# A change to a kernel

A Trainium2 kernel in raw Bass. Each change is traced through the code before it is run; then its result is given, and at the end why.

## The inputs

From the reference program:

~~~python
kernel_name = 'mk_adaln_attn_ffn_d1_seqx_r4_6756a5'
~~~

The reference program's inputs, by name, type and shape:

~~~text
x: float32 [64, 64, 512]
itok_B_0_7: int32 [64]
fside_8xS_0: float32 [8, 64]
itok_B_1_198: int32 [64]
L0_cond_weights: float32 [8, 64, 64]
L0_attn_Wq: float32 [512, 512]
L0_attn_Wk: float32 [512, 512]
L0_attn_Wv: float32 [512, 512]
L0_attn_Wo: float32 [512, 512]
L0_cond2_weights: float32 [200, 64, 64]
L0_ffn_w_up: float32 [1024, 512]
L0_ffn_w_down: float32 [512, 1024]
~~~

## The kernel

This version passes the check below. Parts that the changes do not touch are left out, as marked.

~~~python
from contextlib import ExitStack
import concourse.bass as bass
from concourse import mybir
ALU = mybir.AluOpType
ACT = mybir.ActivationFunctionType
AX = mybir.AxisListType
F32 = mybir.dt.float32
F32R = mybir.dt.float32r
BF16 = mybir.dt.bfloat16
I32 = mybir.dt.int32
RADD = bass.bass_isa.ReduceOp.add
P = 128
B, T, D = 64, 64, 512
H, DH = 16, 32
FF = 1024
NPAIR = B // 2
KC = D // P
FC = FF // P
HC = P // DH
GT = 2 * P
AHEAD = 4
MAGIC = 12582912.0
QB = 127.0
# ... lines 24 to 26 left out
def adaln_attn_ffn(nc, x, idx1, bias_table, idx2, w1, wqT, wkT, wvT, woT, w2, upT, downT, cst, out):
    ctx = ExitStack()
    with ctx:
        def sb(name, shape, dt=F32):
            return ctx.enter_context(nc.sbuf_tensor(name, shape, dt))
        def sem(name):
            return ctx.enter_context(nc.semaphore(name))
        names = ["wk", "wq", "wv", "wo"]
        w_hi = {n: sb(f"{n}_hi", [P, KC, D], F32R) for n in names}
        w_lo = {n: sb(f"{n}_lo", [P, KC, D], F32R) for n in names}
        up_w = sb("up_w", [P, KC, FF], BF16)
        down_w = sb("down_w", [P, FC, D], BF16)
        cst_sb = sb("cst_sb", [P, N_CST])
        alibi = cst_sb[:, 0:H * T].rearrange("p (h k) -> p h k", h=H)
        had = cst_sb[:, H * T:H * T + P]
# ... lines 42 to 48 stand in the diff
        x_in = sb("x_in", [P, 2, D])
        w1_in = sb("w1_in", [P, 2, T])
        bias_in = sb("bias_in", [P, 2, P])
        x_res = sb("x_res", [P, 2, D])
        w2_in = sb("w2_in", [P, 2, T])
        h_sum = sb("h_sum", [P, 2, KC, P])
        h_hi = sb("h_hi", [P, 2, KC, GT], F32R)
        h_lo = sb("h_lo", [P, 2, KC, GT], F32R)
        kT = sb("kT", [P, 2, KC, GT])
        qT = sb("qT", [P, 2, KC, GT])
        v_kd = sb("v_kd", [P, 4, 2, KC // 2, P])
        k_bd = sb("k_bd", [P, 2, KC, 2, P])
        s = sb("s", [P, 2, H, T])
        srow = sb("srow", [P, 3, H])
        pT = sb("pT", [P, 2, KC, P])
        oT_hi = sb("oT_hi", [P, KC, P], F32R)
        oT_lo = sb("oT_lo", [P, KC, P], F32R)
# ... lines 66 to 73 stand in the diff
        sq_hi = sb("sq_hi", [P, FC, P], F32R)
        sq_lo = sb("sq_lo", [P, FC, P], F32R)
        hid = sb("hid", [P, 2, FC, P])
        hid_odd = sb("hid_odd", [P, FC // 2, P])
# ... lines 78 to 83 stand in the diff
        wsum = sb("wsum", [P, 2, 6])
# ... lines 85 to 90 stand in the diff
        s_cst = sem("s_cst")
        p_alibi = sem("p_alibi")
# ... lines 93 to 99 stand in the diff
        s_wlo = sem("s_wlo")
        s_fraw = [sem(f"s_fraw{i}") for i in range(2)]
        a_fsum = sem("a_fsum")
# ... lines 103 to 114 left out
        s_s = sem("s_s")
        s_pt = sem("s_pt")
        s_pv = sem("s_pv")
# ... lines 118 to 124 stand in the diff
        s_scale = sem("s_scale")
        s_down = sem("s_down")
        a_hhi = sem("a_hhi")
        a_qk = sem("a_qk")
        a_v = sem("a_v")
        a_exp = sem("a_exp")
        a_pt = sem("a_pt")
# ... lines 132 to 138 stand in the diff
        a_odd = sem("a_odd")
        d_h = sem("d_h")
        d_hadr = sem("d_hadr")
        d_alibi = sem("d_alibi")
        d_max = sem("d_max")
# ... lines 144 to 155 stand in the diff
        d_fly = sem("d_fly")
        d_colmax = sem("d_colmax")
        d_max2 = sem("d_max2")
# ... lines 159 to 165 left out
        d_g = sem("d_g")
        d_out = sem("d_out")
        d_hlo1 = sem("d_hlo1")
# ... lines 169 to 175 stand in the diff
        def pair(p):
            return 0 <= p < NPAIR
        def jobs_done(c, n):
            return N_JOBS + min(4 * c + n + 1, LAST_JOB)
        def next_group(c):
            return 4 * c < LAST_JOB
        def ring(c, n):
            return bank[2 + (7 * c + n) % 2]
        def cond_out(ps):
            return ps[:, :].rearrange("p (e n) -> p e n", e=2)[:, :, 0:KC * T].rearrange("p e (m t) -> p e m t", m=KC)
        def h_out(c):
            return cond_out((ps67, ps45)[c % 2] if c < AHEAD else ps01)
        pv_out = ps67[:, :].rearrange("p (b n) -> p b n", b=2)[:, :, 0:2 * P].rearrange("p b (a t) -> p b a t", a=KC // 2)
# ... lines 189 to 194 left out
        def ffn_half(n, half):
            return (up_w, down_w)[n][:].rearrange("p a b -> p (a b)")[:, half * HALF:(half + 1) * HALF]
        def butterflies(eng, src, dst, st, done):
# ... lines 198 to 200 left out
            for n, op in enumerate((ALU.add, ALU.subtract)):
# ... lines 202 to 204 left out
        STAGES = {"wk": [(k_bd, 0, KC)], "wq": [(s, 0, KC)], "wv": [(v_kd, 0, KC)], "wo": [(x1, 0, 2), (gT, 2, 3), (gT2, 3, 4)]}
        def part(w, k0, k1):
            return w[:, k0:k1, :].rearrange("p a b -> p (a b)")
        JOBS = [("wk", m) for m in range(KC)] + [("wq", m) for m in range(KC)]
# ... lines 209 to 213 left out
        def load_w1_bias(eng, sl, index):
            for e, b in enumerate(index):
                r = slice(e * T, e * T + T)
                eng.dma_start(w1_in[r, sl, :], w1[bass.ds(b, 1)].rearrange("a c d -> (a c) d")).then_inc(s_cin1[sl], 16)
                eng.dma_start(bias_in[:, sl, r], bias_table[bass.ds(b, 1), :].broadcast_to([P, T])).then_inc(s_cin1[sl], 16)
# ... lines 219 to 224 left out
        def _(sp):
# ... lines 226 to 255 left out
            for c in range(N_STEP):
                if pair(c + 6):
                    load_cond1(c + 6, c + 5)
                if pair(c - 3):
                    sp.wait_ge(d_out, c - 2)
# ... lines 261 to 264 left out
            sp.wait_ge(s_stored[0], 16 * (NPAIR // 2))
            sp.wait_ge(s_stored[1], 16 * (NPAIR // 2))
        @block.tensor
        def _(pe):
            def condition(dst, tokens, w):
                for m in range(KC):
                    for e in range(2):
                        r = slice(e * T, e * T + T)
                        for f in range(2):
                            n = m * P + f * T
                            mm = pe.matmul(dst[f * T:f * T + T, e, m, :], tokens[r, n:n + T], w[r, :], start=True, stop=True)
                return mm
            def cond1(c):
                condition(h_out(c), x_in[:, c % 2, :], w1_in[:, c % 2, :]).then_inc(s_h, 1)
            def split_product(dst, lhs, rhs):
                parts = [(0, 0), (0, 1), (1, 0)]
                for k in range(KC):
                    for n, (a, b) in enumerate(parts):
                        mm = pe.matmul(dst, lhs(a, k), rhs(b, k), start=(k == 0 and n == 0),
                                       stop=(k == KC - 1 and n == 2))
                return mm
# ... lines 286 to 290 left out
            def keep_clock(n, bf, dst=bank[0]):
                for _ in range(n):
                    pe.matmul(dst, bf[:, 0:P], bf[:, 0:512], start=True, stop=True)
            def scores(c):
                pe.wait_ge(a_qk, N_JOBS + 8 * (c // 2))
                pe.wait_ge(a_kbd, c + 1)
                for m in range(KC):
                    for r in range(2):
                        rows = slice(r * T, r * T + T)
                        for e in range(2):
                            t0 = (c % 2) * P + e * T
                            dst = bank[r][e * T:e * T + T, :].rearrange("q (a h b k) -> q a b h k", a=2, h=2, b=2)
                            mm = pe.matmul(dst[:, m // 2, m % 2], qT[rows, (c // 2) % 2, m, t0:t0 + T],
                                           k_bd[rows, c % 2, m, :, e * T:e * T + T], start=True, stop=True)
                        if m == KC - 1:
                            mm.then_inc(s_s, 1)
            def qk(c, n):
                job = 4 * c + n
                if job % N_JOBS == 0:
                    pe.wait_ge(p_hlo, c + 4)
                if n == 0 and c >= 3:
# ... lines 312 to 329 stand in the diff
                              lambda b, k: w[b][:, k, :]).then_inc(s_v, 1)
            def w_total(n):
                pe.wait_ge(s_cst, 16)
                pe.wait_ge(s_fsum, 3 * n + 1)
                pe.matmul(ps_total, wsum[:, n, 5:6].broadcast_to([P, P]), had[:, 0:1], start=True, stop=True).then_inc(s_ftotal, 1)
            def turn_p(c, r):
                if r == 0 and pair(c + AHEAD):
                    pe.wait_ge(d_h, c + AHEAD + 1)
                pe.wait_ge(p_pn, 2 * c + r + 1)
                for m in range(KC):
                    j = 8 * r + 2 * m
                    mm = pe.transpose(bank[r][:, m * P:(m + 1) * P],
                                      s[:, c % 2, j:j + 2, :].rearrange("p h k -> p (h k)"), ident)
# ... lines 343 to 349 stand in the diff
                        n = a * P + e * T
                        for j in range(HC):
                            d = slice(j * DH, j * DH + DH)
                            for b in range(2):
                                rows = slice(b * T, b * T + T)
                                mm = pe.matmul(bank[6 + b][d, n:n + T], v_kd[rows, c % 4, e, a, d],
                                               pT[rows, j // 2, 2 * a + j % 2, e * T:e * T + T], start=True, stop=True)
                mm.then_inc(s_pv, 1)
            def o_product(c):
                if c == 0:
                    pe.wait_ge(s_wlo, 4)
                pe.wait_ge(d_olo, c + 1)
# ... lines 362 to 368 stand in the diff
            def cond2(c):
# ... lines 370 to 389 stand in the diff
                if f == 0:
                    pe.wait_ge(s_fready, 2)
                for m in range(4 * half, 4 * half + 4):
                    for k in range(KC):
                        mm = pe.matmul(ps45[:, m * P:(m + 1) * P], up_w[:, k, m * P:(m + 1) * P], q1T[:, k, :],
                                       start=(k == 0), stop=(k == KC - 1))
                mm.then_inc(s_up, 1)
            def hadamard2(f, half):
                if f == 0:
                    pe.wait_ge(d_hadr, 1)
                pe.wait_ge(d_sqlo, 2 * f + half + 1)
                for part in (sq_hi, sq_lo):
                    mm = pe.matmul(bank[4 + half], had_r[:, :], part[:, 4 * half:4 * half + 4, :].rearrange("p a b -> p (a b)"),
                                   start=part is sq_hi, stop=part is sq_lo)
                mm.then_inc(s_f2, 1)
            def turn_max(f):
                pe.wait_ge(d_colmax, f + 1)
                pe.transpose(ps_max, hid_max[:, :], ident).then_inc(s_maxt, 1)
            def spread_scale(f):
                pe.wait_ge(d_scale2, f + 1)
                pe.matmul(ps_scale, sc2[:, f % 2, 4:5].broadcast_to([P, P]), ident, start=True, stop=True).then_inc(s_scale, 1)
            def down(f):
                if f == 0:
                    pe.wait_ge(s_fready, 4)
# ... lines 414 to 421 stand in the diff
                    pe.wait_ge(d_out, f - 1)
                for k in range(FC):
# ... lines 424 to 430 stand in the diff
            def next_cond1(c):
                pe.wait_ge(s_cin1[c % 2], (c // 2 + 3) * 80)
                pe.wait_ge(d_h, c + AHEAD)
                pe.wait_ge(d_alibi, 2 * c + 2)
                cond1(c + AHEAD)
            def first_job():
                for n, (w, h) in enumerate(((w_hi, h_hi), (w_lo, h_hi), (w_hi, h_lo))):
# ... lines 438 to 440 left out
                    for k in range(KC):
                        mm = pe.matmul(bank[2][:, 0:GT], w["wk"][:, k, 0:P], h[:, 0, k, :], start=(n == 0 and k == 0),
                                       stop=(n == 2 and k == KC - 1))
# ... lines 444 to 450 stand in the diff
            for job in range(1, 8):
                if job % KC == 0:
                    pe.wait_ge(s_wlo, job // KC + 1)
                if job >= 2:
                    pe.wait_ge(a_qk, job - 1)
                qk_job(0, job, bank[2 + job % 2])
                if job >= 6:
                    first_cond1(job - 4)
            for c in range(N_STEP):
# ... lines 460 to 467 left out
                if c == NPAIR + 2:
                    keep_clock(10, up_w[:, 0, :])
                if pair(c - 3):
                    down(c - 3)
                if c == NPAIR + 1:
                    keep_clock(6, up_w[:, 0, :])
                if c == 1:
                    qk(1, 0)
                if pair(c - 1):
                    o_product(c - 1)
# ... lines 478 to 521 stand in the diff
                rows = src.rearrange("(k p) n -> p k n", p=P)
                for t, k0, k1 in STAGES[name]:
                    act.dma_start(flat(t).rearrange("p (k n) -> p k n", k=k1 - k0), rows[:, k0:k1, :]).then_inc(s_wraw[name], 16)
            def split_w(name):
                act.wait_ge(s_wraw[name], 16 * len(STAGES[name]))
                for t, k0, k1 in STAGES[name]:
                    ins = act.activation(part(w_hi[name], k0, k1), flat(t), ACT.Copy)
                ins.then_inc(a_whi, 1)
            def copy_hi(c):
                act.wait_ge(d_h, c + 1)
                act.activation(h_hi[:, (c // 2) % 2, :, (c % 2) * P:(c % 2) * P + P], h_sum[:, c % 2],
                               ACT.Copy).then_inc(a_hhi, 1)
            def copy_qk(count, group, job, src):
                act.wait_ge(s_qk, count)
                name, m = JOBS[job]
                act.activation((kT if name == "wk" else qT)[:, group % 2, m, :], src[:, 0:GT], ACT.Copy).then_inc(a_qk, 1)
            def copy_next_qk(c, n):
                job = 4 * c + n
                copy_qk(N_JOBS + job + 1, 1 + job // N_JOBS, job % N_JOBS, ring(c, (QK0, QK1, QK2, QK3)[n]))
            def copy_v(c):
                act.wait_ge(s_v, c + 1)
                blocks = ring(c, VAL).rearrange("t (a b n) -> t a b n", b=2, n=P)
                for e in range(2):
                    for b in range(2):
                        ins = act.activation(v_kd[b * T:b * T + T, c % 4, e], blocks[e * T:e * T + T, :, b, :], ACT.Copy)
                ins.then_inc(a_v, 1)
            def spread_k(c):
                act.wait_ge(a_qk, N_JOBS * (c // 2) + KC)
                t = slice((c % 2) * P, (c % 2) * P + P)
                for h in range(2):
                    ins = act.activation(k_bd[:, c % 2, :, h, :], kT[:, (c // 2) % 2, :, t], ACT.Copy, scale=slot_mask[:, h:h + 1])
                ins.then_inc(a_kbd, 1)
            def exp(c, half):
                act.wait_ge(d_max, 2 * c + half + 1)
                for j in range(8 * half, 8 * half + 8):
                    ins = act.activation(s[:, c % 2, j, :], s[:, c % 2, j, :], ACT.Exp, bias=srow[:, 0, j:j + 1], scale=-1.0,
                                         accum_out=srow[:, 1, j:j + 1])
                ins.then_inc(a_exp, 1)
            def copy_pt(c, r):
                act.wait_ge(s_pt, 2 * c + r + 1)
                act.activation(pT[:, r].rearrange("p a b -> p (a b)"), bank[r], ACT.Copy).then_inc(a_pt, 1)
            def copy_o(c):
                act.wait_ge(s_pv, c + 1)
# ... lines 565 to 574 stand in the diff
                act.wait_ge(s_up, 2 * f + half + 1)
                act.activation(half_of(sq, half), bank[4 + half], ACT.Relu).then_inc(a_relu, 1)
            def square(f, half):
                act.wait_ge(a_relu, 2 * f + half + 1)
                act.activation(half_of(sq, half), half_of(sq, half), ACT.Square).then_inc(a_sq, 1)
            def square_hi(f, half):
                act.wait_ge(a_sq, 2 * f + half + 1)
                act.activation(half_of(sq_hi, half), half_of(sq, half), ACT.Copy).then_inc(a_sqhi, 1)
            def copy_odd(f, half):
                act.wait_ge(s_f2, 2 * f + half + 1)
                odd = ps_f2[:, 4 * half:4 * half + 4].rearrange("p (a two) t -> p a two t", two=2)[:, :, 1]
                act.activation(hid_odd[:, 2 * half:2 * half + 2, :], odd, ACT.Copy).then_inc(a_odd, 1)
# ... lines 587 to 589 left out
            def w_round(n, half):
                act.wait_ge(s_fsum, 3 * n + 3)
                st = ffn_stage(n, half)
# ... lines 593 to 599 stand in the diff
            act.wait_ge(s_cin1[1], 80)
            load_w("wq", wqT)
            load_w("wv", wvT)
# ... lines 603 to 606 left out
            copy_qk(1, 0, 0, bank[2])
# ... lines 608 to 610 left out
            for job in range(1, 4):
                copy_qk(job + 1, 0, job, bank[2 + job % 2])
            act.wait_ge(s_mask, 1)
            act.wait_ge(s_wlo, 1)
            spread_k(0)
            for job in range(4, 8):
                copy_qk(job + 1, 0, job, bank[2 + job % 2])
                if job == 6:
                    copy_hi(2)
            copy_hi(3)
# ... lines 621 to 626 stand in the diff
                    relu(c - 2, 0)
                    square(c - 2, 0)
                    relu(c - 2, 1)
# ... lines 630 to 634 left out
                if pair(c):
                    exp(c, 0)
# ... lines 637 to 671 stand in the diff
                if c == 1:
# ... lines 673 to 679 stand in the diff
                    dve.tensor_copy(part(w_hi[name], k0, k1), flat(t)).then_inc(d_whi, 1)
            def lo_part(name, hi_done, count):
                dve.wait_ge(hi_done, count)
                for t, k0, k1 in STAGES[name]:
                    ins = dve.tensor_tensor(part(w_lo[name], k0, k1), flat(t), part(w_hi[name], k0, k1).bitcast(F32), ALU.subtract)
                ins.then_inc(s_wlo, 1)
            def w_abs_sum(n, half):
                dve.wait_ge(s_fraw[half], 16 * (n + 1))
                dve.tensor_reduce(wsum[:, n, half:half + 1], ffn_stage(n, half), AX.X, ALU.add,
                                  apply_absolute_value=True).then_inc(d_fsum, 1)
            def add_bias(c):
                dve.wait_ge(s_h, c + 1)
                b = bias_in[:, c % 2, :].rearrange("p (e t) -> p e t", e=2).unsqueeze(2).broadcast_to([P, 2, KC, T])
                dve.tensor_tensor(by_batch(h_sum[:, c % 2]), h_out(c), b, ALU.add).then_inc(d_h, 1)
            def w_total(n):
                dve.wait_ge((d_fsum, a_fsum)[n], 2)
                dve.tensor_tensor(wsum[:, n, 5:6], wsum[:, n, 0:1], wsum[:, n, 1:2], ALU.add).then_inc(s_fsum, 1)
            def w_scale(n):
                dve.wait_ge(s_ftotal, n + 1)
                dve.tensor_scalar(wsum[:, n, 3:4], ps_total, 1.0 / (D * FF), EPS, ALU.mult, ALU.max).then_inc(s_fsum, 1)
                dve.wait_ge(s_fsum, 3 * n + 2)
                dve.reciprocal(wsum[:, n, 4:5], wsum[:, n, 3:4]).then_inc(s_fsum, 1)
            def clip_low(n, half):
                dve.wait_ge(a_fround, 2 * n + half + 1)
                dve.tensor_scalar(ffn_half(n, half), ffn_stage(n, half), MAGIC, -1.0, ALU.subtract, ALU.max).then_inc(s_fclip, 1)
# ... lines 705 to 709 left out
            def add_alibi(c, half):
                hs = slice(8 * half, 8 * half + 8)
                dve.wait_ge(s_s, 2 * c + half + 1)
                dve.scalar_tensor_tensor(s[:, c % 2, hs, :].rearrange("p h k -> p (h k)"), bank[half], -DH ** -0.5,
                                         alibi[:, hs, :].rearrange("p h k -> p (h k)"), ALU.mult, ALU.subtract).then_inc(d_alibi, 1)
            def row_max(c, half):
                hs = slice(8 * half, 8 * half + 8)
                dve.wait_ge(d_alibi, 2 * c + half + 1)
                dve.tensor_reduce(srow[:, 0, hs], s[:, c % 2, hs, :], AX.X, ALU.min).then_inc(d_max, 1)
            def exp_recip(c, half):
                hs = slice(8 * half, 8 * half + 8)
                dve.wait_ge(a_exp, 2 * c + half + 1)
                dve.reciprocal(srow[:, 2, hs], srow[:, 1, hs]).then_inc(d_recip, 1)
            def split_o(c):
                dve.wait_ge(a_ohi, c + 1)
                dve.tensor_tensor(by_bank(oT_lo[:]), pv_out, by_bank(oT_hi[:].bitcast(F32)), ALU.subtract).then_inc(d_olo, 1)
            def add_x(c):
                dve.wait_ge(s_wo, c + 1)
                dve.wait_ge(s_cin2[c % 2], (c - c % 2) * 24 + 48)
# ... lines 729 to 737 stand in the diff
            def invert1(f):
                dve.wait_ge(d_lim1, f + 1)
                dve.reciprocal(sc1[:, f % 2, 2:3], sc1[:, f % 2, 1:2]).then_inc(d_inv1, 1)
            def scale1(f):
                dve.wait_ge(d_inv1, f + 1)
                dve.tensor_scalar(sc1[:, f % 2, 3:4], sc1[:, f % 2, 2:3], QB, D ** -0.5, ALU.mult, ALU.mult).then_inc(d_scale1, 1)
            def back1(f):
                dve.tensor_scalar(sc1[:, f % 2, 4:5], sc1[:, f % 2, 1:2], wsum[:, 0, 3:4], 1.0 / QB, ALU.mult, ALU.mult).then_inc(d_back1, 1)
            def fold1(f):
# ... lines 747 to 759 stand in the diff
                dve.tensor_tensor(sq_lo[:, ms, :], sq[:, ms, :], sq_hi[:, ms, :].bitcast(F32),
                                  ALU.subtract).then_inc(d_sqlo, 1)
            def fly0(f, half):
# ... lines 763 to 766 left out
                for n, op in enumerate((ALU.add, ALU.subtract)):
# ... lines 768 to 774 left out
            def col_max(f):
                dve.wait_ge(d_fly, 8 * f + 8)
                dve.tensor_reduce(hid_max[:, :], hid[:, 0].rearrange("p m t -> p t m"), AX.X, ALU.max,
                                  apply_absolute_value=True).then_inc(d_colmax, 1)
            def max2(f):
                dve.wait_ge(s_maxt, f + 1)
                dve.tensor_reduce(sc2[:, f % 2, 0:1], ps_max, AX.X, ALU.max).then_inc(d_max2, 1)
            def limit2(f):
                dve.wait_ge(d_fold1, f + 1)
                dve.wait_ge(d_max2, f + 1)
                dve.tensor_scalar(sc2[:, f % 2, 2:3], sc2[:, f % 2, 0:1], sc2[:, f % 2, 1:2], EPS, ALU.mult, ALU.max).then_inc(d_lim2, 1)
            def invert2(f):
                dve.wait_ge(d_lim2, f + 1)
                dve.reciprocal(sc2[:, f % 2, 3:4], sc2[:, f % 2, 2:3]).then_inc(d_inv2, 1)
            def scale2(f):
                dve.wait_ge(d_inv2, f + 1)
                dve.tensor_scalar(sc2[:, f % 2, 4:5], sc2[:, f % 2, 3:4], sc2[:, f % 2, 1:2], QB, ALU.mult, ALU.mult).then_inc(d_scale2, 1)
            def back2(f):
                dve.tensor_scalar(sc2[:, f % 2, 5:6], sc2[:, f % 2, 2:3], wsum[:, 1, 3:4], 1.0 / QB, ALU.mult, ALU.mult).then_inc(d_back2, 1)
            def apply_scale2(f):
                dve.wait_ge(s_scale, f + 1)
                dve.tensor_tensor(hid[:, 1], hid[:, 0], ps_scale.unsqueeze(1).broadcast_to([P, FC, P]), ALU.mult).then_inc(d_scaled, 1)
            def round2(f):
                dve.wait_ge(d_scaled, f + 1)
                dve.tensor_scalar(q2, hid[:, 1], MAGIC, MAGIC, ALU.add, ALU.subtract).then_inc(d_round2, 1)
            def clip2(f):
                dve.wait_ge(d_round2, f + 1)
                dve.tensor_scalar(q2T[:], q2, QB, -QB, ALU.min, ALU.max).then_inc(d_q2t, 1)
            def add_out(f):
                sl = f % 2
                dve.wait_ge(s_down, f + 1)
                dve.wait_ge(d_back2, f + 1)
                if f >= 2:
                    dve.wait_ge(s_stored[sl], (f - sl) * 8)
                dve.scalar_tensor_tensor(out_sb[:, sl, :], ring(f + 3, DOWN), sc2[:, sl, 5:6], x1[:, sl, :],
                                         ALU.mult, ALU.add).then_inc(d_out, 1)
# ... lines 811 to 814 left out
            dve.wait_ge(a_hhi, 2)
            dve.tensor_tensor(h_lo[:, 0, :, P:GT], h_sum[:, 1], h_hi[:, 0, :, P:GT].bitcast(F32), ALU.subtract).then_inc(d_hlo1, 1)
# ... lines 817 to 823 stand in the diff
                dve.wait_ge(p_hlo, 2)
                if c == 3:
                    dve.wait_ge(d_hlo1, 1)
                add_bias(c)
            w_total(0)
# ... lines 829 to 860 stand in the diff
                    dve.wait_ge(d_g, 2)
# ... lines 862 to 874 stand in the diff
                    dve.wait_ge(p_hlo, c + 3)
                    add_bias(c + AHEAD)
# ... lines 877 to 908 stand in the diff
                    hi_part("wo")
                    lo_part("wo", d_whi, 4)
# ... lines 911 to 916 left out
        def _(pool):
            def split_lo(c, count=1):
                pool.wait_ge(a_hhi, c + 1)
                dst = (slice(None), (c // 2) % 2, slice(None), slice((c % 2) * P, (c % 2) * P + P))
                pool.tensor_tensor(h_lo[dst], h_sum[:, c % 2], h_hi[dst].bitcast(F32), ALU.subtract).then_inc(p_hlo, count)
            def normalize(c, half):
                hs = slice(8 * half, 8 * half + 8)
                pool.wait_ge(d_recip, 2 * c + half + 1)
                pool.tensor_tensor(s[:, c % 2, hs, :], s[:, c % 2, hs, :], srow[:, 2, hs].unsqueeze(2).broadcast_to([P, 8, T]),
                                   ALU.mult).then_inc(p_pn, 1)
            split_lo(0, 2)
            pool.wait_ge(s_cst, 16)
            pool.tensor_tensor(slot_mask[:, :], head_mask[:, 0:2], head_mask[:, 2:4], ALU.add).then_inc(s_mask, 1)
# ... lines 930 to 937 left out
            def turn_g(f):
                pool.wait_ge(a_g, f + 1)
# ... lines 940 to 948 stand in the diff
                if pair(c + AHEAD):
                    split_lo(c + AHEAD)
# ... lines 951 to 953 left out
def _constants():
# ... lines 955 to 957 left out
    bias = np.where(k <= q, 1.0, 0.0)[:, None, :] * slopes[None, :, None] * (k - q)[:, None, :]
    bias = np.where((k <= q)[:, None, :], bias, -1e30).reshape(P, H * T)
    had = np.ones((1, 1))
    while had.shape[0] < P:
        had = np.block([[had, had], [had, -had]])
    mask = (np.arange(P)[:, None] // DH == np.arange(HC)[None, :])
    return np.concatenate([bias, had, np.eye(P), mask], axis=1).astype(np.float32)
def kernel(**inputs):
# ... lines 966 to 974 left out
    for name in _ORDER:
        a = _np.asarray(inputs[name])
        if name == "x":
            a = a.reshape(B * T, D)
# ... lines 979 to 982 left out
    o = nc.dram_tensor("out_0_dram", (B * T, D), F32, kind="ExternalOutput").ap()
    adaln_attn_ffn(nc, *args, o)
    r = _run(nc, [arrays], core_ids=[0])
    return r.results[0]["out_0_dram"].reshape(B, T, D)
~~~

## The check

Each version is built for the chip and then run in the instruction-level simulator with its race detector on. The run must end, and the outputs must be finite and agree with the reference within bounds. A version can fail by a data race, a semaphore race, a deadlock, NaN or inf, wrong values, a read of memory that it has not written, or a refusal by the build. The simulator fills memory that was never written with NaN and refuses most reads of bytes that still belong to an earlier tile.

## Change 1, to the kernel above

~~~diff
--- before.py
+++ after.py
@@ -42,7 +42,6 @@
         ident = cst_sb[:, H * T + P:H * T + 2 * P]
         head_mask = cst_sb[:, H * T + 2 * P:]
         slot_mask = sb("slot_mask", [P, 2])
-        ident_bf = sb("ident_bf", [P, P], BF16)
         had_r = sb("had_r", [P, P], F32R)
         idx_sb = sb("idx_sb", [1, 2 * B], I32)
         first_act = sb("first_act", [P, 1])
@@ -66,8 +65,10 @@
         x1 = sb("x1", [P, 2, D])
         gT = sb("gT", [P, KC, P])
         gT2 = sb("gT2", [P, KC, P])
-        y1 = sb("y1", [P, D])
-        q1 = sb("q1", [P, D], BF16)
+        g_hi = sb("g_hi", [P, KC, P], F32R)
+        g_lo = sb("g_lo", [P, KC, P], F32R)
+        y_max = sb("y_max", [P, P])
+        q1 = sb("q1", [P, KC, P], BF16)
         q1T = sb("q1T", [P, KC, P], BF16)
         late = sb("late", [P, HALF])
         sq = late[:, 0:FF].rearrange("p (m t) -> p m t", m=FC)
@@ -78,6 +79,7 @@
         hid_max = sb("hid_max", [P, P])
         q2 = hid_odd[:].rearrange("p m t -> p (m t)").bitcast(BF16).rearrange("p (m t) -> p m t", m=FC)
         q2T = sb("q2T", [P, FC, P], BF16)
+        zeros = q2T[:].rearrange("p m t -> p (m t)")
         out_sb = late[:, FF:HALF].rearrange("p (s n) -> p s n", s=2)
         sc1 = sb("sc1", [P, 2, 6])
         sc2 = sb("sc2", [P, 2, 6])
@@ -85,6 +87,7 @@
         ps01, ps23, ps45, ps67 = [ctx.enter_context(nc.psum_tensor(f"bank{i}{i + 1}", [P, 1024], F32)) for i in (0, 2, 4, 6)]
         bank = [ps[:, n * 512:n * 512 + 512] for ps in (ps01, ps23, ps45, ps67) for n in range(2)]
         ps_max, ps_scale, ps_total = bank[5][:, 0:P], bank[5][:, P:2 * P], bank[5][:, 2 * P:2 * P + 1]
+        ps_max1, ps_scale1 = bank[7][:, 2 * P:3 * P], bank[7][:, 3 * P:4 * P]
         ps_f2 = ps45[:, :].rearrange("p (m t) -> p m t", m=FC)
         s_idx1 = sem("s_idx1")
         s_idx2 = sem("s_idx2")
@@ -93,7 +96,6 @@
         s_alibi = sem("s_alibi")
         s_mask = sem("s_mask")
         s_zero = sem("s_zero")
-        s_identb = sem("s_identb")
         s_wraw = {n: sem(f"s_{n}_raw") for n in names}
         a_whi = sem("a_whi")
         d_whi = sem("d_whi")
@@ -118,7 +120,8 @@
         s_wo = sem("s_wo")
         s_g = sem("s_g")
         s_f1 = sem("s_f1")
-        s_q1t = sem("s_q1t")
+        s_maxt1 = sem("s_maxt1")
+        s_scale1 = sem("s_scale1")
         s_up = sem("s_up")
         s_f2 = sem("s_f2")
         s_maxt = sem("s_maxt")
@@ -132,7 +135,8 @@
         a_kbd = sem("a_kbd")
         a_ohi = sem("a_ohi")
         a_g = sem("a_g")
-        a_y1 = sem("a_y1")
+        a_ghi = sem("a_ghi")
+        a_y = sem("a_y")
         a_relu = sem("a_relu")
         a_sq = sem("a_sq")
         a_sqhi = sem("a_sqhi")
@@ -144,12 +148,14 @@
         d_recip = sem("d_recip")
         d_olo = sem("d_olo")
         d_x1 = sem("d_x1")
+        d_colmax1 = sem("d_colmax1")
         d_max1 = sem("d_max1")
         d_lim1 = sem("d_lim1")
         d_inv1 = sem("d_inv1")
         d_scale1 = sem("d_scale1")
         d_back1 = sem("d_back1")
         d_fold1 = sem("d_fold1")
+        d_scaled1 = sem("d_scaled1")
         d_q1 = sem("d_q1")
         d_q1t = sem("d_q1t")
         d_sqlo = sem("d_sqlo")
@@ -169,7 +175,8 @@
         p_hlo = sem("p_hlo")
         p_pn = sem("p_pn")
         p_g = sem("p_g")
-        DOWN, WO, QK0, VAL, QK1, QK2, QK3 = range(7)
+        p_glo = sem("p_glo")
+        DOWN, WO, QK0, QK1, VAL, QK2, QK3 = range(7)
         N_STEP = NPAIR + 3
         N_JOBS = 2 * KC
         LAST_JOB = 4 * (NPAIR - 2)
@@ -312,18 +319,23 @@
                     pe.wait_ge(d_out, c - 2)
                 elif n == 0 and c >= 1:
                     pe.wait_ge(a_qk, jobs_done(c - 1, 2))
-                if n == 1:
+                elif n == 0:
+                    pe.wait_ge(a_v, 1)
+                if n == 1 and c >= 1:
+                    pe.wait_ge(d_x1, c)
+                if n == 2:
+                    pe.wait_ge(a_qk, jobs_done(c, 1))
+                if n == 3:
                     pe.wait_ge(a_qk, jobs_done(c, 0))
-                if n == 2:
                     pe.wait_ge(a_v, c + 1)
-                if n == 3:
-                    pe.wait_ge(a_qk, jobs_done(c, 1))
                 qk_job(1 + job // N_JOBS, job % N_JOBS, ring(c, (QK0, QK1, QK2, QK3)[n]))
             def v_product(c):
                 if c == 0:
                     pe.wait_ge(s_wlo, 3)
+                elif next_group(c):
+                    pe.wait_ge(a_qk, jobs_done(c, 0))
                 else:
-                    pe.wait_ge(d_x1, c)
+                    pe.wait_ge(d_out, c - 2)
                 w, h = (w_hi["wv"], w_lo["wv"]), (h_hi, h_lo)
                 t = slice((c % 2) * P, (c % 2) * P + P)
                 split_product(ring(c, VAL), lambda a, k: h[a][:, (c // 2) % 2, k, t],
@@ -343,7 +355,8 @@
                 mm.then_inc(s_pt, 1)
             def pv(c):
                 if c >= 1:
-                    pe.wait_ge(a_y1, c)
+                    pe.wait_ge(a_y, c)
+                    pe.wait_ge(d_colmax1, c)
                 pe.wait_ge(a_pt, 2 * c + 2)
                 for a in range(KC // 2):
                     for e in range(2):
@@ -362,7 +375,7 @@
                 if next_group(c):
                     pe.wait_ge(a_qk, jobs_done(c, 3))
                 else:
-                    pe.wait_ge(d_out, c - 2)
+                    pe.wait_ge(a_v, c + 1)
                 w, o = (w_hi["wo"], w_lo["wo"]), (oT_hi, oT_lo)
                 split_product(ring(c + 1, WO), lambda a, k: o[a][:, k, :],
                               lambda b, k: w[b][:, k, :]).then_inc(s_wo, 1)
@@ -370,20 +383,20 @@
                 pe.wait_ge(d_x1, c + 1)
                 condition(cond_out(ps67), x1[:, c % 2, :], w2_in[:, c % 2, :]).then_inc(s_g, 1)
             def hadamard1(f):
-                if f == NPAIR - 1:
-                    pe.wait_ge(d_g, 4)
-                else:
-                    pe.wait_ge(p_g, 4 * f + 4)
-                for m in range(KC):
-                    mm = pe.matmul(bank[6][:, m * P:(m + 1) * P], gT[:, m, :], had, start=True, stop=True)
+                if f == 0:
+                    pe.wait_ge(d_hadr, 1)
+                pe.wait_ge(a_ghi, f + 1)
+                pe.wait_ge(p_glo, f + 1)
+                for part in (g_hi, g_lo):
+                    mm = pe.matmul(bank[6], had_r[:, :], part[:].rearrange("p a b -> p (a b)"),
+                                   start=part is g_hi, stop=part is g_lo)
                 mm.then_inc(s_f1, 1)
-            def turn_q1(f):
-                if f == 0:
-                    pe.wait_ge(s_identb, 1)
-                pe.wait_ge(d_q1, f + 1)
-                for m in range(KC):
-                    mm = pe.transpose(bank[4].bitcast(BF16)[:, m * P:(m + 1) * P], q1[:, m * P:(m + 1) * P], ident_bf[:, :])
-                mm.then_inc(s_q1t, 1)
+            def turn_max1(f):
+                pe.wait_ge(d_colmax1, f + 1)
+                pe.transpose(ps_max1, y_max[:, :], ident).then_inc(s_maxt1, 1)
+            def spread_scale1(f):
+                pe.wait_ge(d_scale1, f + 1)
+                pe.matmul(ps_scale1, sc1[:, f % 2, 3:4].broadcast_to([P, P]), ident, start=True, stop=True).then_inc(s_scale1, 1)
             def up(f, half):
                 if half == 0:
                     pe.wait_ge(d_q1t, f + 1)
@@ -414,8 +427,6 @@
                 pe.wait_ge(d_q2t, f + 1)
                 if next_group(f + 2):
                     pe.wait_ge(a_qk, jobs_done(f + 2, 2))
-                elif pair(f + 2):
-                    pe.wait_ge(a_v, f + 3)
                 elif pair(f + 1):
                     pe.wait_ge(d_x1, f + 2)
                 else:
@@ -424,7 +435,7 @@
                     mm = pe.matmul(ring(f + 3, DOWN), q2T[:, k, :], down_w[:, k, :], start=(k == 0), stop=(k == FC - 1))
                 mm.then_inc(s_down, 1)
             pe.wait_ge(s_zero, 1)
-            keep_clock(27, y1[:, :].bitcast(BF16))
+            keep_clock(27, zeros)
             def first_cond1(c):
                 pe.wait_ge(s_cin1[c % 2], 80 * (c // 2 + 1))
                 cond1(c)
@@ -444,7 +455,7 @@
                 mm.then_inc(s_qk, 1)
             first_cond1(0)
             first_cond1(1)
-            keep_clock(7, y1[:, :].bitcast(BF16), bank[3])
+            keep_clock(7, zeros, bank[3])
             pe.wait_ge(s_wlo, 1)
             pe.wait_ge(a_hhi, 2)
             first_job()
@@ -478,44 +489,47 @@
                 if pair(c - 2):
                     hadamard2(c - 2, 0)
                     hadamard2(c - 2, 1)
+                if c == 1:
+                    qk(1, 1)
+                if pair(c - 1):
+                    cond2(c - 1)
                 if next_group(c) and c != 1:
                     qk(c, 0)
-                if pair(c + AHEAD) and c > 0:
+                    qk(c, 1)
+                if pair(c + AHEAD):
                     next_cond1(c)
-                if pair(c - 1):
-                    cond2(c - 1)
                 if pair(c) and c > 0:
                     v_product(c)
-                if c == 0:
-                    next_cond1(c)
-                if next_group(c):
-                    qk(c, 1)
                 if c == 1:
                     w_total(1)
                 if c == NPAIR:
                     keep_clock(12, up_w[:, 0, :])
-                if pair(c - 1):
-                    hadamard1(c - 1)
                 if c == NPAIR + 1:
                     keep_clock(22, up_w[:, 0, :])
                 if pair(c - 2):
                     turn_max(c - 2)
-                if pair(c):
-                    turn_p(c, 0)
+                if pair(c - 1):
+                    hadamard1(c - 1)
                 if next_group(c):
                     qk(c, 2)
-                if pair(c):
-                    turn_p(c, 1)
+                if c == NPAIR:
+                    keep_clock(6, up_w[:, 0, :])
+                if pair(c - 1):
+                    turn_max1(c - 1)
+                if pair(c):
+                    turn_p(c, 0)
                 if c >= NPAIR:
                     keep_clock(5, up_w[:, 0, :])
                 if pair(c - 2):
                     spread_scale(c - 2)
+                if pair(c):
+                    turn_p(c, 1)
                 if next_group(c):
                     qk(c, 3)
+                if pair(c - 1):
+                    spread_scale1(c - 1)
                 if pair(c):
                     pv(c)
-                if pair(c - 1):
-                    turn_q1(c - 1)
         @block.scalar
         def _(act):
             def load_w(name, src):
@@ -565,10 +579,20 @@
                 act.activation(by_bank(oT_hi[:]), pv_out, ACT.Copy).then_inc(a_ohi, 1)
             def copy_g(c):
                 act.wait_ge(s_g, c + 1)
+                if c >= 1:
+                    act.wait_ge(d_q1, c)
                 act.activation(by_batch(gT[:]), cond_out(ps67), ACT.Copy).then_inc(a_g, 1)
-            def scale_y1(f):
-                act.wait_ge(d_scale1, f + 1)
-                act.activation(y1[:, :], bank[6], ACT.Copy, bias=MAGIC, scale=sc1[:, f % 2, 3:4]).then_inc(a_y1, 1)
+            def split_g(f):
+                if f == NPAIR - 1:
+                    act.wait_ge(d_g, 4)
+                else:
+                    act.wait_ge(p_g, 4 * f + 4)
+                if f >= 1:
+                    act.wait_ge(s_f1, f)
+                act.activation(g_hi[:], gT[:], ACT.Copy).then_inc(a_ghi, 1)
+            def copy_y(f):
+                act.wait_ge(s_f1, f + 1)
+                act.activation(gT[:].rearrange("p a b -> p (a b)"), bank[6], ACT.Copy).then_inc(a_y, 1)
             def half_of(t, half):
                 return t[:, 4 * half:4 * half + 4, :].rearrange("p a b -> p (a b)")
             def relu(f, half):
@@ -593,7 +617,7 @@
                 act.activation(st, st, ACT.Copy, bias=MAGIC, scale=wsum[:, n, 4:5]).then_inc(a_fround, 1)
             load_w("wk", wkT)
             act.wait_ge(s_zero, 1)
-            act.activation(first_act[:, :], y1[:, 0:1], ACT.Copy)
+            act.activation(first_act[:, :], zeros[:, 0:1], ACT.Copy)
             act.wait_ge(s_idx1, 16)
             load_w1_bias(act, 1, first_index(act, 1))
             act.wait_ge(s_cin1[0], 80)
@@ -621,6 +645,8 @@
             w_round(0, 0)
             w_round(0, 1)
             for c in range(N_STEP):
+                if pair(c + 1):
+                    spread_k(c + 1)
                 if c == 2:
                     act.wait_ge(s_fclip, 3)
                 if pair(c - 2):
@@ -637,35 +663,37 @@
                 if pair(c - 2):
                     copy_odd(c - 2, 0)
                     copy_odd(c - 2, 1)
-                if next_group(c):
+                if c == 0:
+                    act.wait_ge(s_wlo, 3)
+                    copy_v(0)
+                if c == 1:
+                    copy_next_qk(1, 0)
+                    copy_next_qk(1, 1)
+                if pair(c - 1):
+                    copy_g(c - 1)
+                if next_group(c) and c != 1:
                     copy_next_qk(c, 0)
                 if pair(c):
                     exp(c, 1)
                 if c == 1:
                     w_abs_sum(1, 1)
-                if pair(c - 1):
-                    copy_g(c - 1)
-                if pair(c):
-                    if c == 0:
-                        act.wait_ge(s_wlo, 3)
+                if next_group(c) and c != 1:
+                    copy_next_qk(c, 1)
+                if pair(c - 1):
+                    split_g(c - 1)
+                if pair(c) and c > 0:
                     copy_v(c)
-                if next_group(c):
-                    copy_next_qk(c, 1)
                 if c == 1:
                     w_round(1, 0)
+                if pair(c - 1):
+                    copy_y(c - 1)
                 if pair(c + AHEAD):
                     copy_hi(c + AHEAD)
-                if pair(c + 1):
-                    spread_k(c + 1)
                 if pair(c):
                     copy_pt(c, 0)
-                if pair(c - 1):
-                    scale_y1(c - 1)
+                    copy_pt(c, 1)
                 if next_group(c):
                     copy_next_qk(c, 2)
-                if pair(c):
-                    copy_pt(c, 1)
-                if next_group(c):
                     copy_next_qk(c, 3)
                 if pair(c):
                     copy_o(c)
@@ -673,7 +701,7 @@
                     w_round(1, 1)
         @block.vector
         def _(dve):
-            dve.memset(y1[:, 0:2 * P], 0.0).then_inc(s_zero, 1)
+            dve.memset(zeros[:, 0:4 * P], 0.0).then_inc(s_zero, 1)
             def hi_part(name):
                 dve.wait_ge(s_wraw[name], 16 * len(STAGES[name]))
                 for t, k0, k1 in STAGES[name]:
@@ -729,9 +757,13 @@
                 if c >= 2:
                     dve.wait_ge(d_out, c - 1)
                 dve.tensor_tensor(x1[:, c % 2, :], ring(c + 1, WO), x_res[:, c % 2, :], ALU.add).then_inc(d_x1, 1)
+            def col_max1(f):
+                dve.wait_ge(s_f1, f + 1)
+                dve.tensor_reduce(y_max[:, :], bank[6].rearrange("p (m t) -> p t m", m=KC), AX.X, ALU.max,
+                                  apply_absolute_value=True).then_inc(d_colmax1, 1)
             def max1(f):
-                dve.wait_ge(s_f1, f + 1)
-                dve.tensor_reduce(sc1[:, f % 2, 0:1], bank[6], AX.X, ALU.max, apply_absolute_value=True).then_inc(d_max1, 1)
+                dve.wait_ge(s_maxt1, f + 1)
+                dve.tensor_reduce(sc1[:, f % 2, 0:1], ps_max1, AX.X, ALU.max).then_inc(d_max1, 1)
             def limit1(f):
                 dve.wait_ge(d_max1, f + 1)
                 dve.tensor_scalar(sc1[:, f % 2, 1:2], sc1[:, f % 2, 0:1], D ** -0.5, EPS, ALU.mult, ALU.max).then_inc(d_lim1, 1)
@@ -747,13 +779,16 @@
                 dve.wait_ge(d_back1, f + 1)
                 dve.tensor_scalar(sc2[:, f % 2, 1:2], sc1[:, f % 2, 4:5], sc1[:, f % 2, 4:5], FF ** -0.5,
                                   ALU.mult, ALU.mult).then_inc(d_fold1, 1)
+            def apply_scale1(f):
+                dve.wait_ge(s_scale1, f + 1)
+                dve.wait_ge(a_y, f + 1)
+                dve.tensor_tensor(gT[:], gT[:], ps_scale1.unsqueeze(1).broadcast_to([P, KC, P]), ALU.mult).then_inc(d_scaled1, 1)
             def round1(f):
-                dve.wait_ge(a_y1, f + 1)
-                dve.tensor_scalar(q1[:, :], y1[:, :], MAGIC, QB, ALU.subtract, ALU.min).then_inc(d_q1, 1)
-            def copy_q1t(f):
-                dve.wait_ge(s_q1t, f + 1)
-                dve.tensor_scalar(q1T[:].rearrange("p a b -> p (a b)"), bank[4].bitcast(BF16)[:, 0:D], -QB, None,
-                                  ALU.max).then_inc(d_q1t, 1)
+                dve.wait_ge(d_scaled1, f + 1)
+                dve.tensor_scalar(q1[:], gT[:], MAGIC, MAGIC, ALU.add, ALU.subtract).then_inc(d_q1, 1)
+            def clip1(f):
+                dve.wait_ge(d_q1, f + 1)
+                dve.tensor_scalar(q1T[:], q1[:], QB, -QB, ALU.min, ALU.max).then_inc(d_q1t, 1)
             def square_lo(f, half):
                 dve.wait_ge(a_sqhi, 2 * f + half + 1)
                 ms = slice(4 * half, 4 * half + 4)
@@ -817,7 +852,6 @@
             lo_part("wq", a_whi, 1)
             lo_part("wv", a_whi, 2)
             dve.wait_ge(s_cst, 16)
-            dve.tensor_copy(ident_bf[:, :], ident).then_inc(s_identb, 1)
             dve.tensor_copy(had_r[:, :], had).then_inc(d_hadr, 1)
             for c in range(2, 4):
                 w_abs_sum(0, c - 2)
@@ -829,32 +863,31 @@
             dve.wait_ge(p_alibi, 4)
             w_scale(0)
             for c in range(N_STEP):
-                if pair(c - 2):
-                    copy_q1t(c - 2)
+                if pair(c - 1):
+                    split_o(c - 1)
+                if pair(c):
+                    add_alibi(c, 0)
                 if pair(c - 3):
-                    clip2(c - 3)
-                if pair(c - 1):
-                    split_o(c - 1)
-                if pair(c):
-                    add_alibi(c, 0)
+                    back2(c - 3)
+                if pair(c - 2):
+                    fold1(c - 2)
+                if pair(c):
+                    row_max(c, 0)
                     add_alibi(c, 1)
-                    row_max(c, 0)
+                if pair(c - 3):
+                    add_out(c - 3)
+                if pair(c):
                     row_max(c, 1)
                 if c == 2:
                     clip_low(1, 1)
                 if pair(c - 2):
                     square_lo(c - 2, 0)
-                if pair(c - 3):
-                    add_out(c - 3)
-                if pair(c - 2):
                     square_lo(c - 2, 1)
                 if pair(c - 1):
                     add_x(c - 1)
                 if pair(c - 2):
                     fly0(c - 2, 0)
                     fly0(c - 2, 1)
-                if pair(c):
-                    exp_recip(c, 0)
                 if c == NPAIR:
                     dve.wait_ge(a_g, c)
                     butterflies(dve, gT[:], gT2[:], 0, d_g)
@@ -862,13 +895,16 @@
                     butterflies(dve, gT2[:], gT[:], 1, d_g)
                 if pair(c - 2):
                     fly1(c - 2)
-                    fold1(c - 2)
                     fly2(c - 2)
+                if pair(c):
+                    exp_recip(c, 0)
+                if pair(c - 2):
+                    col_max(c - 2)
                 if pair(c + AHEAD) and c > 0:
                     dve.wait_ge(p_hlo, c + 3)
                     add_bias(c + AHEAD)
                 if pair(c - 2):
-                    col_max(c - 2)
+                    max2(c - 2)
                 if pair(c):
                     exp_recip(c, 1)
                 if c == 0:
@@ -877,32 +913,30 @@
                 if c == 1:
                     w_total(1)
                     w_scale(1)
+                if pair(c - 2):
+                    limit2(c - 2)
+                    invert2(c - 2)
+                if pair(c - 1):
+                    col_max1(c - 1)
+                if pair(c - 2):
+                    scale2(c - 2)
                 if pair(c - 1):
                     max1(c - 1)
-                if pair(c - 2):
-                    max2(c - 2)
-                if pair(c - 1):
                     limit1(c - 1)
-                if pair(c - 2):
-                    limit2(c - 2)
-                if pair(c - 1):
                     invert1(c - 1)
-                if pair(c - 2):
-                    invert2(c - 2)
-                if pair(c - 1):
                     scale1(c - 1)
                 if pair(c - 2):
-                    scale2(c - 2)
-                if pair(c - 2):
-                    back2(c - 2)
+                    apply_scale2(c - 2)
+                if pair(c - 1):
+                    apply_scale1(c - 1)
+                    round1(c - 1)
+                    clip1(c - 1)
+                if pair(c - 2):
+                    round2(c - 2)
                 if pair(c - 1):
                     back1(c - 1)
                 if pair(c - 2):
-                    apply_scale2(c - 2)
-                if pair(c - 1):
-                    round1(c - 1)
-                if pair(c - 2):
-                    round2(c - 2)
+                    clip2(c - 2)
                 if c == 0:
                     clip_low(0, 0)
                     clip_low(0, 1)
@@ -940,9 +974,14 @@
                 butterflies(pool, gT[:], gT2[:], 0, p_g)
                 pool.wait_ge(p_g, 4 * f + 2)
                 butterflies(pool, gT2[:], gT[:], 1, p_g)
+            def split_g_lo(f):
+                pool.wait_ge(a_ghi, f + 1)
+                pool.tensor_tensor(g_lo[:], gT[:], g_hi[:].bitcast(F32), ALU.subtract).then_inc(p_glo, 1)
             for c in range(N_STEP):
                 if 0 <= c - 1 < NPAIR - 1:
                     turn_g(c - 1)
+                if pair(c - 1):
+                    split_g_lo(c - 1)
                 if pair(c):
                     normalize(c, 0)
                     normalize(c, 1)
~~~

### Trace

1. The diff, in order.
   - Buffers: `ident_bf` and `y1` go. `g_hi`, `g_lo` [P,4,128] F32R and `y_max` [P,128] arrive. `q1` becomes feature-major bf16. `zeros` is a view of `q2T`.
   - PSUM: `ps_max1` is bank 7 columns 256:384 and `ps_scale1` is bank 7 columns 384:512.
   - Semaphores: `s_identb`, `s_q1t`, `a_y1` go; `s_maxt1`, `s_scale1`, `a_ghi`, `a_y`, `d_colmax1`, `d_scaled1`, `p_glo` arrive.
   - The ring order becomes DOWN, WO, QK0, QK1, VAL, QK2, QK3. Waits in `qk`, `v_product`, `o_product` and `down` follow it; `pv` waits `a_y` and `d_colmax1`.
   - PE: `hadamard1` uses `had_r` with hi and lo parts in bank 6. `turn_max1` and `spread_scale1` write bank 7. The step is reordered.
   - ScalarE: `split_g`, `copy_y` (bank 6 to `gT`), a wait in `copy_g`, `spread_k(c + 1)` at the step head, reordering.
   - VectorE: `zeros` memset, `col_max1` (reads bank 6), `max1` from `ps_max1`, `apply_scale1`, `round1`, `clip1`, reordering.
   - GpSimd: `split_g_lo`.

2. Does SBUF still fit? Removed: 256 + 2048 bytes. Added: 4096 + 512. Growth is 2304.
   - Weights hi and lo 65536, up and down 16384, cst 5136, slot mask, `had_r`, idx, first_act 1036: 88092.
   - x_in, w1_in, bias_in, x_res, w2_in, h_sum 14336: 102428. h_hi, h_lo, kT, qT, v_kd, k_bd, s seven times 8192: 159772.
   - srow 192, pT 4096, oT 4096, x1 4096, gT and gT2 4096, g_hi and g_lo 4096, y_max 512, q1 and q1T 2048: 183004.
   - late, with HALF = 2048 from its two 1024-column views, 8192; sq_hi and sq_lo 8192; hid 8192; hid_odd 2048; hid_max 512; q2T 2048; sc1, sc2, wsum 144: 212332.
   Usable space is 224 KiB less 16 KiB, about 212,800. It fits by about 500 bytes before small paddings.

3. Are `zeros` written before they are read? `dve.memset(zeros[:, 0:4 * P], 0.0)` writes 512 bf16 columns, and `keep_clock` reads `bf[:, 0:512]` after `s_zero`. The first later writer of `q2T` is `clip2(0)`, far down a chain through PE. Closed.

4. Ring reuse, bank 2 + (7c+n)%2: each position must wait for the reader two positions back.
   - Middle step c=10: QK0 (72) follows DOWN (70), `d_out >= 8`, from `add_out(7)`. QK1 follows WO, `d_x1 >= 10`. VAL follows QK0, `jobs_done(10,0)`. QK2 follows QK1. QK3 follows VAL, `a_v >= 11`. DOWN of step 11 follows QK2, WO follows QK3. All match.
   - Step 0: `qk(0,0)` waits `a_v >= 1`. The visible PE body has `v_product` only for c > 0; the call for 0 must be in left-out lines, as it had to be before. `copy_v(0)` now precedes `copy_next_qk(0,0)`, so no cycle appears.
   - Tail: `o_product(30)` at 218 follows VAL(30) at 214, `a_v >= 31`. `down(28)` at 217 follows WO(29) at 211, `d_x1 >= 30`. `down(31)` at 238 follows `down(29)` at 224, `d_out >= 30`. All agree.

5. Does `spread_k(c + 1)` at the head read ready keys and free slots? At c=1 it waits `a_qk >= 12`, reached by the four jobs of step 0. It overwrites `k_bd[0]`, last read by `scores(0)`; `exp(0,1)` earlier on ScalarE waited `d_max >= 2`, which rests on `s_s >= 2`. Ordered.

6. The `gT` chain for f=0, at c=1. `copy_g` raises `a_g`; GpSimd runs the butterflies; `split_g` waits `p_g >= 4`; `split_g_lo` waits `a_ghi >= 1`; `hadamard1` waits both. `copy_y` overwrites `gT` only after `s_f1 >= 1`, so after `p_glo`. `copy_g(1)` waits `d_q1 >= 1`, after `round1(0)` read `gT`. The SBUF side holds, and no wait is circular. F32R with F32R is used in `hadamard1`, and `split_g_lo` touches only SBUF, so GpSimd is legal.

7. Is the quantization right? `y_max[p,t]` is the maximum over four chunks; the transpose puts tokens on partitions, and the reduce gives one maximum per token. The broadcast matmul against `ident` puts scale[t] in column t of every partition. Adding and subtracting MAGIC rounds, then `clip1` clips. The values agree in form with the old row form.

8. Who reads bank 6 after `hadamard1(0)`? ScalarE: `copy_y` waits only `act.wait_ge(s_f1, f + 1)` and reads `bank[6]`. VectorE: `col_max1` waits only `dve.wait_ge(s_f1, f + 1)` and reads `bank[6]`. Can another wait order them? `col_max1` waits on nothing from `copy_y`; `a_y` is taken later, in `apply_scale1`. `copy_y` waits on nothing from `col_max1`. Preceding queue items, such as `copy_v(1)` on ScalarE and `exp_recip(1,1)` on VectorE, give no edge between the two reads. The Trainium skill's PSUM page says ScalarE-read against VectorE-read on one bank and quadrant raises `PSUM_COLLISION`, even for reads. The old `scale_y1` waited `d_scale1`, which followed `max1`; that order is gone. Two unordered accesses share one bank.

9. Who touches bank 7 after `spread_scale1(0)`? PE at c=1 issues `spread_scale1(0)` and then `pv(1)`. `pv(1)` waits `a_y >= 1`, `d_colmax1 >= 1`, `a_pt >= 4`, then writes `bank[6 + b]`, so bank 7 columns 0:256. VectorE runs `apply_scale1(0)` after `s_scale1 >= 1`, reading bank 7 columns 384:512 on all partitions.
   Does any wait of `pv(1)` follow that read? `a_y` and `d_colmax1` concern bank 6. `a_pt >= 4` comes from `copy_pt(1,1)`, fed by `turn_p(1,1)`, issued before `spread_scale1(0)`. No PE wait names `d_scaled1`. So PE writes bank 7 while VectorE may be reading it, and both become ready when the scale matmul ends. Disjoint columns do not help: the same page reports that collisions occur on disjoint columns of a bank, and asks for guarding by bank and quadrant. At c=2 the same pair recurs, `pv(2)` against `apply_scale1(1)`.

10. Other bank 7 uses: `cond2(1)` waits `d_x1 >= 2`, and `add_x(1)` sits behind `apply_scale1(0)` on VectorE. `spread_scale1` waits `d_scale1`, behind `max1`. Bank 5: `up(1)` waits `d_q1t >= 2`, and `clip1(1)` sits behind `apply_scale2(0)`. These are ordered.

11. Weighing. Space, ring, waits and arithmetic hold on the printed lines. Two bank conflicts remain from step 1 onward: `copy_y` against `col_max1` in bank 6, met first, and `pv` against `apply_scale1` in bank 7, a write against a read. Neither pair shares conflicting bytes, so a checker that looks only at byte overlap would let them through; that is the doubt. The forecast is a data race by PSUM bank conflict.

Verdict before the run: it fails with a data race (chance of passing: 27 in 100).

### Result

The version failed with a data race.

~~~text
PsumBankConflict: PSUM bank conflict (core 0): Activation READ(bank67) and the earlier DVE READ(bank67) both use PSUM bank 6, partitions 0-31, and nothing orders them: the earlier instruction is DVE instruction #44 and engine Activation is only synchronized with DVE instructions through #43.
Prior Instruction I-12436 : DVE TensorReduce wait:S[s_f1]>=1 out=[dt.float32@y_max_set:[[128, 128], [1, 128]]] in=[dt.float32@bank67_set:[[1024, 128], [1, 128], [128, 4]]] op=AluOpType.max axis=AxisListType.X apply_absolute_value=True  update:S[d_colmax1]++1
Current Instruction I-10336 : ACT Activation wait:S[s_f1]>=1 out=[dt.float32@gT_set:[[512, 128], [1, 512]]] in=[dt.float32@bank67_set:[[1024, 128], [1, 512]], 0, 1, 0] func=ActivationFunctionType.Copy  update:S[a_y]++1
~~~

## Trying a fix

Step 8 found this fault: `copy_y` (I-10336) and `col_max1` (I-12436, DVE instruction #44) both wait only `s_f1` before reading bank 6. Step 9's write against a read, `pv` against `apply_scale1` in bank 7, is the same slip. Each later access needs the earlier one's semaphore.

~~~diff
--- before.py
+++ after.py
@@ -358,4 +358,5 @@
                     pe.wait_ge(a_y, c)
                     pe.wait_ge(d_colmax1, c)
+                    pe.wait_ge(d_scaled1, c)
                 pe.wait_ge(a_pt, 2 * c + 2)
                 for a in range(KC // 2):
@@ -592,4 +593,5 @@
                 act.activation(g_hi[:], gT[:], ACT.Copy).then_inc(a_ghi, 1)
             def copy_y(f):
+                act.wait_ge(d_colmax1, f + 1)
                 act.wait_ge(s_f1, f + 1)
                 act.activation(gT[:].rearrange("p a b -> p (a b)"), bank[6], ACT.Copy).then_inc(a_y, 1)
~~~

`copy_y` now reads bank 6 after `col_max1`, and `pv(c)` writes bank 7 after `apply_scale1(c - 1)`. No printed wait closes a cycle: `col_max1` needs only ScalarE work queued before `copy_y`, and `apply_scale1` needs `spread_scale1`, issued before `pv`. No storage is added. Left-out lines, or a further conflict hidden by the first stop, keep some doubt; a pass is more likely than not. Chance of passing: 80 in 100.

The patched version passed the check.

The run confirms that the message's cause is gone in the simulator; the patched version was not run on a chip. The patch cures the fault. The `d_scaled1` hunk was not tested alone, since the first run stopped at bank 6. Given up is the overlap of the two bank 6 reads, and of `pv` with `apply_scale1`. `col_max1` could instead have waited `a_y`. With the new wait, `d_colmax1` in `pv` adds no order.

## Why change 1 failed

Two engines may not use one PSUM bank and quadrant unordered, reads against reads included; the rule stands in the Trainium skill's PSUM page, and the message applies it. Before the change the wait on `d_scale1`, which descends from `max1`, put ScalarE's read second.

A chip would be harmed if the reads overlapped: the page reports `PSUM_COLLISION`, status 1004 and wrong data for ScalarE-read with VectorE-read.

The trace in hindsight. The forecast was right, and step 8 decided it. One count is short: steps 10 and 11 leave only two bank conflicts, but `copy_o(1)` also reads bank 7, through `pv_out`, on `s_pv` alone, and nothing in the failing version orders it with `apply_scale1(0)`. It follows from the same missing order before `pv`, and the patched version's wait there closes it too. Step 4 rested on a left-out line for the first `v_product` call and said so.

The doubt in step 11, whether a check by byte overlap would let the pair through, is settled by the message: two reads suffice. The conflict of step 9 was not reached by the failing run, so no message confirms it; it rests on the code.

To carry over. When a change adds or moves an access to a PSUM bank, check that waits order it against every access that another engine makes to the same bank and quadrant, reads against reads and disjoint columns included. A producer's semaphore on which two readers both wait does not order those readers against each other.
